# A change to a kernel

A Trainium2 kernel in Tile for eight cores. Each change is traced through the code before it is run; then its result is given, and at the end why.

## The reference

~~~python
import numpy as np
import jax
import jax.numpy as jnp
def _softmax(x, axis=-1):
    return jax.nn.softmax(x, axis=axis)
def _gelu(x):
    return jax.nn.gelu(x, approximate=True)
def _silu(x):
    return jax.nn.silu(x)
def _sigmoid(x):
    return jax.nn.sigmoid(x)
def _layernorm(x, axis=-1, eps=1e-05):
    m = jnp.mean(x, axis=axis, keepdims=True)
    v = jnp.var(x, axis=axis, keepdims=True)
    return (x - m) / jnp.sqrt(v + eps)
def _scatter_add(tgt, idx, src, axis=0):
    return tgt.at[idx].add(src)
def _segment_sum(src, seg, n):
    return jax.ops.segment_sum(src, seg, n)
kernel_name = 'mk_adj_resnorm_d1_adj_r2_06c082'
def setup_float32(seed: int=0):
    np.random.seed(seed)
    _w = jnp.asarray
    def _rec_inputs():
        import jax
        import jax.numpy as jnp
        _gk = jax.random.key(0)
        x = -0.0002928 + 1 * jax.random.normal(jax.random.fold_in(_gk, 1), (8, 2048, 128), jnp.float32)
        _a = jax.random.bernoulli(jax.random.fold_in(_gk, 2), 0.0078125, (8, 2048, 2048))
        _a = jnp.logical_or(_a, jnp.eye(2048, dtype=bool))
        _af = _a.astype(jnp.float32)
        _af = _af * jax.random.uniform(jax.random.fold_in(_gk, 3), (8, 2048, 2048), jnp.float32, 0.05, 1)
        adj = _af
        return (x, adj)
    x, adj = _rec_inputs()
    def _L0_gnn_setup():
        import jax, jax.numpy as jnp
        import numpy as np
        ALPHA = 0.2
        MLP_ALPHA = 0.01
        EPS = 1e-05
        def leaky(x, a):
            return jnp.where(x >= 0, x, a * x)
        key = jax.random.key(0)
        ks = jax.random.split(key, 12)
        B, N, FIN, FOUT, K = (4, 2048, 128, 128, 64)
        s = 0.05
        return {'h': jax.random.normal(ks[0], (B, N, FIN), jnp.float32), 'adj': jax.random.uniform(ks[1], (B, N, N), jnp.float32), 'W': jax.random.normal(ks[2], (FIN, FOUT), jnp.float32) * s, 'a': jax.random.normal(ks[3], (FOUT, 1), jnp.float32) * s, 'ln_g': jnp.ones((FOUT,), jnp.float32), 'ln_b': jnp.zeros((FOUT,), jnp.float32), 'W1': jax.random.normal(ks[4], (FOUT, FOUT), jnp.float32) * s, 'b1': jnp.zeros((FOUT,), jnp.float32), 'W2': jax.random.normal(ks[5], (FOUT, FOUT), jnp.float32) * s, 'b2': jnp.zeros((FOUT,), jnp.float32), 'W3': jax.random.normal(ks[6], (FOUT, FOUT), jnp.float32) * s, 'b3': jnp.zeros((FOUT,), jnp.float32), 'k': K}
    _L0_gnn_all = _L0_gnn_setup()
    _L0_gnn_in = {k: v for k, v in _L0_gnn_all.items() if k in ('W', 'a', 'ln_g', 'ln_b', 'W1', 'b1', 'W2', 'b2', 'W3', 'b3')}
    del _L0_gnn_all
    return {'x': x, 'adj': adj, 'L0_gnn_W': _L0_gnn_in['W'], 'L0_gnn_a': _L0_gnn_in['a'], 'L0_gnn_ln_g': _L0_gnn_in['ln_g'], 'L0_gnn_ln_b': _L0_gnn_in['ln_b'], 'L0_gnn_W1': _L0_gnn_in['W1'], 'L0_gnn_b1': _L0_gnn_in['b1'], 'L0_gnn_W2': _L0_gnn_in['W2'], 'L0_gnn_b2': _L0_gnn_in['b2'], 'L0_gnn_W3': _L0_gnn_in['W3'], 'L0_gnn_b3': _L0_gnn_in['b3']}
def reference_float32(x, adj, L0_gnn_W, L0_gnn_a, L0_gnn_ln_g, L0_gnn_ln_b, L0_gnn_W1, L0_gnn_b1, L0_gnn_W2, L0_gnn_b2, L0_gnn_W3, L0_gnn_b3):
    import jax
    import jax.numpy as jnp
    def _L0_gnn_ref(h, adj, W, a, ln_g, ln_b, W1, b1, W2, b2, W3, b3, k):
        import jax, jax.numpy as jnp
        import numpy as np
        ALPHA = 0.2
        MLP_ALPHA = 0.01
        EPS = 1e-05
        def leaky(x, a):
            return jnp.where(x >= 0, x, a * x)
        Wh = h @ W
        B, N, Fd = Wh.shape
        C = N // k
        Whc = Wh.reshape(B, C, k, Fd)
        e = leaky(jnp.squeeze(Whc @ a, -1), ALPHA)
        idx = jnp.arange(C)
        blocks = adj.reshape(B, C, k, C, k)[:, idx, :, idx, :]
        blocks = jnp.transpose(blocks, (1, 0, 2, 3))
        scores = jax.nn.softmax(blocks * e[..., :, None], axis=-1)
        out = jnp.einsum('bcij,bcjf->bcif', scores, Whc)
        y = leaky(out @ W1 + b1, MLP_ALPHA)
        y = leaky(y @ W2 + b2, MLP_ALPHA)
        y = y @ W3 + b3
        z = y + out
        mu = jnp.mean(z, axis=-1, keepdims=True)
        var = jnp.var(z, axis=-1, keepdims=True)
        z = (z - mu) / jnp.sqrt(var + EPS) * ln_g + ln_b
        return z.reshape(B, N, Fd)
    x = _layernorm(x + _L0_gnn_ref(x, adj, L0_gnn_W, L0_gnn_a, L0_gnn_ln_g, L0_gnn_ln_b, L0_gnn_W1, L0_gnn_b1, L0_gnn_W2, L0_gnn_b2, L0_gnn_W3, L0_gnn_b3, 64), axis=-1)
    return x
_drawn_inputs = setup_float32
def setup_float32(seed=0):
    import zlib
    import numpy as np
    out = dict(_drawn_inputs(seed))
    spreads = {'L0_gnn_ln_g': (1.0, 0.2),
     'L0_gnn_ln_b': (0.0, 0.1),
     'L0_gnn_b1': (0.0, 0.1),
     'L0_gnn_b2': (0.0, 0.1),
     'L0_gnn_b3': (0.0, 0.1)}
    factors = {'adj': 6.205, 'L0_gnn_a': 5.857}
    for name, (base, spread) in spreads.items():
        noise = np.random.default_rng([zlib.crc32(name.encode()), seed]).standard_normal(out[name].shape)
        drawn = base * np.exp(spread * noise) if base else spread * noise
        out[name] = jnp.asarray(drawn.astype(out[name].dtype))
    for name, factor in factors.items():
        out[name] = (out[name] * factor).astype(out[name].dtype)
    return out
def setup_inputs():
    return {k: jnp.asarray(v).astype(jnp.bfloat16) for k, v in setup_float32(0).items()}
def reference(**inputs):
    out = reference_float32(**{k: v.astype(jnp.float32) for k, v in inputs.items()})
    return jax.tree.map(lambda v: v.astype(jnp.bfloat16), out)
~~~

## The kernel

This version passes the check below.

~~~python
from concourse import bass, mybir
from concourse.libnrt import ArmIdentity, get_dma_mask_from_physical
BF = mybir.dt.bfloat16
F32 = mybir.dt.float32
ACTF = mybir.ActivationFunctionType
ALU = mybir.AluOpType
AX = mybir.AxisListType
ET = mybir.EngineType
SIZES = (4, 4, 4, 4)
STARTS = tuple(sum(SIZES[:c]) for c in range(len(SIZES)))
NCH = len(SIZES)
EPS = 1e-5
TAGS = {"A": 3, "Y": 3, "R": 2}
ARMS = [ArmIdentity(k, n=128) for k in range(128)]
BY_LOGICAL = {a.logical: a for a in ARMS}
def input_shard_spec():
    b = ("core_a", "core_b", "hbm")
    return {"x": (b, None, None), "adj": (b, None, None)}
def _ap(base, offset, dims):
    return bass.AP(tensor=base.tensor, offset=base.offset + offset, ap=dims)
def kernel(tc, ins, outs):
    nc = tc.nc
    x, adj, out = ins["x"], ins["adj"], outs[0]
    ab = adj[0, 0:1, 0:1]
    n0 = SIZES[0]
    n1 = SIZES[1]
    groups = ((0, n0), (n0, n1), (n0 + n1, 16 - n0 - n1))
    with tc.sbuf_pool(name="const", bufs=1) as cp, \
         tc.sbuf_pool(name="io", bufs=1) as io, \
         tc.sbuf_pool(name="work", bufs=2) as wk, \
         tc.psum_pool(name="ps", bufs=1) as ps:
        hng, adg, apg = [], [], []
        for g, (t0, n) in enumerate(groups):
            hng.append(io.tile([128, n, 128], BF, name=f"hn{g}"))
            adg.append(io.tile([128, n, 64], BF, name=f"ad{g}"))
            apg.append(io.tile([128, n, 128], BF, name=f"ap{g}"))
        def view(tiles, c):
            g = min(c, 2)
            t0 = STARTS[c] - groups[g][0]
            return tiles[g][:, t0:t0 + SIZES[c], :]
        xi = [io.tile([128, n, 128], BF, name=f"xi{c}") for c, n in enumerate(SIZES)]
        res = [io.tile([128, n, 128], BF, name=f"res{c}") for c, n in enumerate(SIZES)]
        recv = [io.tile([128, 7, n * 128], BF, name=f"recv{c}") for c, n in enumerate(SIZES)]
        ident = cp.tile([128, 128], BF, name="ident")
        nc.vector.memset(ident[:], 0.0)
        nc.gpsimd.affine_select(out=ident[:], in_=ident[:], compare_op=ALU.not_equal, fill=1.0, base=0,
                                pattern=[[-1, 128]], channel_multiplier=1)
        for t in apg:
            nc.vector.memset(t[:], 0.0)
        def load_h(g, eng):
            t0, n = groups[g]
            eng.dma_start(out=hng[g][:], in_=x[0, t0 * 128:(t0 + n) * 128, :].rearrange("(t p) f -> p t f", p=128))
        def load_adj(g, padded, eng):
            t0, n = groups[g]
            for h in range(2):
                src = _ap(ab, (2 * t0 + h) * 64 * 2049, [[2048, 64], [128 * 2049, n], [1, 64]])
                if padded:
                    dst = apg[g][h * 64:(h + 1) * 64, :, h * 64:(h + 1) * 64]
                else:
                    dst = adg[g][h * 64:(h + 1) * 64, :, :]
                eng.dma_start(out=dst, in_=src)
        def load_xi(c, eng):
            t0, n = STARTS[c], SIZES[c]
            eng.dma_start(out=xi[c][:], in_=x[0, t0 * 128:(t0 + n) * 128, :].rearrange("(p r) f -> p r f", p=128))
        wts = {n: cp.tile([128, 128], BF, name="w_" + n) for n in ("W", "W1", "W2", "W3")}
        arow = cp.tile([128, 128], BF, name="arow")
        gcol = cp.tile([128, 1], BF, name="gcol")
        brow = {n: cp.tile([128, 128], BF, name="row_" + n) for n in ("b1", "b2", "b3", "ln_b")}
        def load_row(t, src, eng):
            eng.dma_start(out=t[:], in_=_ap(src, 0, [[0, 128], [1, 128]]))
        load_h(0, nc.sync)
        nc.scalar.dma_start(out=wts["W"][:], in_=ins["L0_gnn_W"][:, :])
        load_row(arow, ins["L0_gnn_a"][0:1, 0:1], nc.scalar)
        load_adj(0, False, nc.sync)
        load_adj(0, True, nc.sync)
        nc.scalar.preload_act_table_set("natural_log_exp_and_others")
        for n in ("W1", "W2", "W3"):
            nc.gpsimd.dma_start(out=wts[n][:], in_=ins["L0_gnn_" + n][:, :])
        load_row(brow["ln_b"], ins["L0_gnn_ln_b"][0:1], nc.gpsimd)
        nc.gpsimd.dma_start(out=gcol[:], in_=ins["L0_gnn_ln_g"][:].rearrange("(p o) -> p o", o=1))
        for n in ("b1", "b2", "b3"):
            load_row(brow[n], ins["L0_gnn_" + n][0:1], nc.sync)
        for g in (1, 2):
            load_h(g, nc.sync)
            load_adj(g, False, nc.sync)
            load_adj(g, True, nc.sync)
            if g == 1:
                load_xi(0, nc.sync)
        for c in range(1, NCH):
            load_xi(c, nc.sync)
        epst = cp.tile([128, 1], F32, name="epst")
        nc.vector.memset(epst[:], EPS)
        bones = cp.tile([128, 128], BF, name="bones")
        nc.vector.memset(bones[:], 0.0)
        for h in range(2):
            nc.vector.memset(bones[h * 64:(h + 1) * 64, h * 64:(h + 1) * 64], 1.0)
        i2 = cp.tile([128, 64, 4], BF, name="i2")
        for h in range(2):
            sl = slice(h * 64, (h + 1) * 64)
            nc.vector.tensor_copy(i2[sl, :, :], ident[sl, sl].unsqueeze(2).to_broadcast([64, 64, 4]))
        cmat = cp.tile([128, 128], BF, name="cmat")
        nc.vector.tensor_scalar(cmat[:], ident[:], -1.0 / 128, None, ALU.add)
        pts = [cp.tile([128, 4, 128], BF, name=f"pt{i}") for i in range(2)]
        for t in pts:
            nc.vector.memset(t[:], 0.0)
        ones = cp.tile([128, 1], BF, name="ones")
        nc.vector.memset(ones[:], 1.0)
        i4 = cp.tile([128, 128, 4], BF, name="i4")
        nc.gpsimd.tensor_copy(i4[:], ident[:].unsqueeze(2).to_broadcast([128, 128, 4]))
        navg = cp.tile([128, 1], BF, name="navg")
        nc.vector.memset(navg[:], -1.0 / 128)
        avg = cp.tile([128, 1], BF, name="avg")
        nc.vector.memset(avg[:], 1.0 / 128)
        PE, ACT, DVE, POOL = "PE", "ACT", "DVE", "POOL"
        ops, by_name = [], {}
        def op(name, eng, dur, deps, fn, prio, alloc=None, frees=(), at=0.0):
            o = dict(name=name, eng=eng, dur=dur, deps=deps, fn=fn, prio=prio, alloc=alloc, frees=frees, at=at)
            ops.append(o)
            by_name[name] = o
        def act(cols, extra=0):
            return cols / 1.2 + 51 + extra
        def dve(cols, rate=0.96):
            return cols / rate + 69
        def pe(cols, k=1):
            return cols / 1.9 + 12 * k
        T = {}
        def psum(tag, shape, dt, name):
            return ps.tile(shape, dt, name=name, tag=tag, bufs=TAGS[tag])
        def prep_op(name, eng, pairs, deps, prio, scale=None, at=0.0, transpose=None):
            def f_mm():
                if transpose is not None:
                    p = psum("Y", [128, 128], BF, "prep_tp")
                    nc.tensor.transpose(p[:], transpose()[:], ident[:])
                else:
                    p = psum("Y", [128, 128], F32, "prep_ps")
                    for i, (l, r) in enumerate(pairs):
                        nc.tensor.matmul(p[:], T[l][:], T[r][:], start=(i == 0), stop=(i == len(pairs) - 1))
                T["ps_" + name] = p
            def f_keep():
                t = cp.tile([128, 128], BF, name=name)
                p = T["ps_" + name]
                if eng == ACT:
                    nc.scalar.activation(t[:], p[:], ACTF.Copy, scale=1.0 if scale is None else scale)
                elif scale is None:
                    nc.vector.tensor_copy(t[:], p[:])
                else:
                    nc.vector.tensor_scalar(t[:], p[:], scale, None, ALU.mult)
                T[name] = t
            op("ps_" + name, PE, 110 * max(1, len(pairs or ())), deps, f_mm, prio, alloc="Y", at=at)
            op(name, eng, act(128) if eng == ACT else dve(128), ["ps_" + name], f_keep, prio, frees=("ps_" + name,))
        T["W1"], T["W2"], T["W3"], T["C"], T["I"] = wts["W1"], wts["W2"], wts["W3"], cmat, ident
        T["b2"] = brow["b2"]
        def f_wprod():
            T["wprod"] = cp.tile([128, 128], F32, name="wprod")
            nc.vector.tensor_tensor(T["wprod"][:], wts["W"][:], arow[:], ALU.mult)
        def f_wa():
            T["wa"] = cp.tile([128, 1], BF, name="wa")
            with nc.allow_low_precision("bf16 attention vector"):
                nc.vector.tensor_reduce(T["wa"][:], T["wprod"][:], AX.X, ALU.add)
        op("wprod", DVE, 202, [], f_wprod, -2, at=3600)
        op("wa", DVE, 202, ["wprod"], f_wa, -2)
        prep_op("WT", ACT, None, [], 0.4, transpose=lambda: wts["W"], at=3300)
        prep_op("W1p", DVE, [("WT", "W1")], ["WT"], 0.4, at=4000)
        prep_op("W1pT", ACT, [("W1", "WT")], ["WT"], 0.5, scale=0.01, at=4000)
        prep_op("W12", DVE, [("W1pT", "W2")], ["W1pT"], 0.5, at=4900)
        prep_op("W2T", ACT, None, [], 0.5, transpose=lambda: wts["W2"], at=4900)
        prep_op("W3T", ACT, None, [], 0.5, transpose=lambda: wts["W3"], at=5400)
        prep_op("B1T", DVE, None, [], 0.5, transpose=lambda: brow["b1"], scale=0.01, at=5500)
        prep_op("B2", ACT, [("B1T", "W2"), ("I", "b2")], ["B1T"], 0.5, at=6000)
        prep_op("W3C", DVE, [("W3T", "C")], ["W3T"], 0.6)
        prep_op("W23", ACT, [("W2T", "W3C")], ["W2T", "W3C"], 0.6, scale=0.01)
        prep_op("WCt", DVE, [("WT", "C"), ("W1pT", "W23")], ["W23", "W1pT"], 0.6)
        prep_op("B2T", DVE, None, ["B2"], 0.6, transpose=lambda: T["B2"], scale=0.01)
        prep_op("B3T", ACT, None, [], 0.6, transpose=lambda: brow["b3"], at=6300)
        prep_op("B3", ACT, [("B3T", "C"), ("B2T", "W3C")], ["B3T", "B2T", "W3C"], 0.6)
        T["B1"] = brow["b1"]
        def f_dgg():
            gf = cp.tile([128, 1], F32, name="gf")
            nc.vector.tensor_copy(gf[:], gcol[:])
            T["dgg"] = cp.tile([128, 128], BF, name="dgg")
            nc.vector.tensor_scalar(T["dgg"][:], cmat[:], gf[:, 0:1], None, ALU.mult)
        op("dgg", DVE, 400, [], f_dgg, 0.7, at=6500)
        def f_lnbc():
            lsum = cp.tile([128, 1], F32, name="lsum")
            nc.vector.tensor_reduce(lsum[:], brow["ln_b"][:], AX.X, ALU.add)
            lmean = cp.tile([128, 1], F32, name="lmean")
            nc.vector.tensor_scalar(lmean[:], lsum[:], -1.0 / 128, None, ALU.mult)
            T["lnbc"] = cp.tile([128, 128], BF, name="lnbc")
            nc.vector.tensor_scalar(T["lnbc"][:], brow["ln_b"][:], lmean[:, 0:1], None, ALU.add)
        op("lnbc", DVE, 700, [], f_lnbc, 0.45, at=6000)
        def tiny(shape, name, dt=F32):
            return wk.tile(shape, dt, name=name, tag=name, bufs=3)
        def big(shape, name, bufs=2, dt=BF):
            return wk.tile(shape, dt, name=name, tag=name, bufs=bufs)
        def add_chunk(c):
            n = SIZES[c]
            N = n * 128
            K = {}
            g = min(c, 2)
            hn, ad, apd = view(hng, c), view(adg, c), view(apg, c)
            t_h = (2900, 7000, 9500)[g]
            t_a = (4000, 8200, 11500)[g]
            t_x = 8500 if c == 0 else 12000 + 500 * c
            pa, pb, pc = c + 0.3, c, c - 0.2
            def o(name, eng, dur, deps, prio, alloc=None, frees=(), at=0.0):
                def deco(fn):
                    def q(d):
                        return d[1:] if d[0] == "!" else f"{d}.{c}"
                    op(f"{name}.{c}", eng, dur, [q(d) for d in deps], fn, prio, alloc, [q(d) for d in frees], at)
                return deco
            @o("amx", DVE, dve(64 * n), [], pa, at=t_a)
            def _():
                K["am"] = tiny([128, 2, n], "am")
                nc.vector.tensor_reduce(K["am"][:, 0, :], ad, AX.X, ALU.max)
            @o("amn", DVE, dve(64 * n), ["amx"], pa, at=t_a)
            def _():
                nc.vector.tensor_reduce(K["am"][:, 1, :], ad, AX.X, ALU.min)
            @o("htp", PE, pe(N), [], pa, alloc="A", at=t_h)
            def _():
                K["ht_ps"] = psum("A", [128, N], BF, "ht_ps")
                for m in range(n):
                    nc.tensor.transpose(K["ht_ps"][:, m * 128:(m + 1) * 128], hn[:, m, :], ident[:])
            @o("ht", ACT, act(N), ["htp"], pa, frees=["htp"])
            def _():
                K["ht"] = big([128, N], "ht")
                nc.scalar.copy(K["ht"][:], K["ht_ps"][:])
            @o("ex", PE, 2 * n * 32, ["ht", "!wa"], pa, alloc="A")
            def _():
                K["ex"] = psum("A", [128, 2, n], F32, "ex_ps")
                for m in range(n):
                    nc.tensor.matmul(K["ex"][:, 0, m:m + 1], K["ht"][:, m * 128:(m + 1) * 128], T["wa"][:], start=True, stop=True)
                hv = K["ht"][:].rearrange("k (p r) -> k r p", r=n)
                for r in range(n):
                    nc.tensor.matmul(K["ex"][:, 1, r:r + 1], hv[:, r, :], navg[:], start=True, stop=True)
            @o("e2", DVE, 70, ["ex"], pa)
            def _():
                K["e2"] = tiny([128, n], "e2")
                nc.vector.tensor_scalar(K["e2"][:], K["ex"][:, 0, :], 0.2, None, ALU.mult)
            @o("el", DVE, 73, ["e2"], pa, frees=["ex"])
            def _():
                K["el"] = tiny([128, n], "el", BF)
                nc.vector.tensor_tensor(K["el"][:], K["ex"][:, 0, :], K["e2"][:], ALU.max)
            @o("em", DVE, 77, ["el", "amn"], pa)
            def _():
                K["em"] = tiny([128, 2, n], "em")
                nc.vector.scalar_tensor_tensor(K["em"][:], K["am"][:], -1.0, K["el"][:].unsqueeze(1).to_broadcast([128, 2, n]), ALU.mult, ALU.mult)
            @o("de", DVE, dve(64 * n, 1.92), ["el"], pa)
            def _():
                K["de"] = big([128, 64, n], "de")
                nc.vector.tensor_tensor(K["de"][:], i2[:, :, 0:n], K["el"][:].unsqueeze(1).to_broadcast([128, 64, n]), ALU.mult)
            @o("nm", DVE, 73, ["em"], pa)
            def _():
                K["nm"] = tiny([128, n], "nm", BF)
                nc.vector.tensor_tensor(K["nm"][:], K["em"][:, 0, :], K["em"][:, 1, :], ALU.min)
            @o("dm", DVE, dve(64 * n, 1.92), ["nm"], pa)
            def _():
                K["dm"] = big([128, 64, n], "dm")
                nc.vector.tensor_tensor(K["dm"][:], i2[:, :, 0:n], K["nm"][:].unsqueeze(1).to_broadcast([128, 64, n]), ALU.mult)
            @o("nx", ACT, 54, ["ex"], pa + 0.2, frees=["ex"])
            def _():
                K["nx"] = tiny([128, n], "nx")
                nc.scalar.copy(K["nx"][:], K["ex"][:, 1, :])
            @o("s1", PE, pe(64 * n, n), ["de"], pa, alloc="A")
            def _():
                K["s"] = psum("A", [128, n, 64], F32, "s_ps")
                for m in range(n):
                    nc.tensor.matmul(K["s"][:, m, :], apd[:, m, :], K["de"][:, :, m], start=(m == 0), stop=False)
            @o("s2", PE, pe(64 * n, n), ["dm", "s1"], pa)
            def _():
                for m in range(n):
                    nc.tensor.matmul(K["s"][:, m, :], bones[:], K["dm"][:, :, m], start=False, stop=(m == n - 1))
            @o("exp", ACT, 2 * act(64 * n), ["s2"], pa, frees=["s1"])
            def _():
                pt = pts[c % len(pts)]
                for h in range(2):
                    sl = slice(h * 64, (h + 1) * 64)
                    nc.scalar.activation(pt[sl, 0:n, sl], K["s"][sl], ACTF.Exp)
                K["PT"] = pt[:, 0:n, :].rearrange("k m c -> k (m c)")
            @o("g", PE, pe(N, n), ["exp"], pa, alloc="A")
            def _():
                K["g"] = psum("A", [128, N], F32, "g_ps")
                for m in range(n):
                    nc.tensor.matmul(K["g"][:, m * 128:(m + 1) * 128], hn[:, m, :], K["PT"][:, m * 128:(m + 1) * 128], start=True, stop=True)
            @o("GT", ACT, act(N), ["g"], pa, frees=["g"])
            def _():
                K["GT"] = big([128, N], "GT")
                nc.scalar.copy(K["GT"][:], K["g"][:])
            @o("d", PE, n * 32, ["exp"], pa + 0.2, alloc="A")
            def _():
                K["d"] = psum("A", [128, n], F32, "d_ps")
                pv = K["PT"].rearrange("k (p r) -> k r p", r=n)
                for r in range(n):
                    nc.tensor.matmul(K["d"][:, r:r + 1], pv[:, r, :], ones[:], start=True, stop=True)
            @o("eps2", ACT, 54, ["d"], pa + 0.2, frees=["d"])
            def _():
                K["eps2"] = tiny([128, n], "eps2")
                nc.scalar.activation(K["eps2"][:], K["d"][:], ACTF.Square, scale=float(EPS ** 0.5))
            @o("xpb", POOL, 1105 * n / 4, ["!lnbc"], pa, at=t_x)
            def _():
                K["xpb"] = big([128, n, 128], "xpb", 3)
                nc.gpsimd.tensor_tensor(K["xpb"][:], xi[c][:], T["lnbc"][:].unsqueeze(1).to_broadcast([128, n, 128]), ALU.add)
            @o("xpc", POOL, 1000 * n / 4, ["xpb", "nx"], pa)
            def _():
                K["xpc"] = big([128, n, 128], "xpc", 3)
                nc.gpsimd.tensor_tensor(K["xpc"][:], K["xpb"][:], K["nx"][:].unsqueeze(2).to_broadcast([128, n, 128]), ALU.add)
            def chain(key, first, *pairs):
                if first:
                    K[key] = psum("Y", [128, N], F32, key)
                for i, (l, r, last) in enumerate(pairs):
                    nc.tensor.matmul(K[key][:], T[l][:], r, start=(first and i == 0), stop=last)
            @o("y1a", PE, pe(N), ["exp"], pb, alloc="Y")
            def _():
                chain("y1p", True, ("B1", K["PT"], False))
            @o("y1b", PE, pe(N), ["y1a", "GT", "!W1p"], pb)
            def _():
                chain("y1p", False, ("W1p", K["GT"][:], True))
            @o("y1", ACT, act(N), ["y1b"], pb, frees=["y1a"])
            def _():
                K["y1"] = big([128, N], "y1")
                nc.scalar.activation(K["y1"][:], K["y1p"][:], ACTF.Relu, scale=0.99)
            @o("y2a", PE, pe(2 * N), ["y1b", "!W12", "!B2"], pb, alloc="Y")
            def _():
                chain("y2p", True, ("B2", K["PT"], False), ("W12", K["GT"][:], False))
            @o("y2b", PE, pe(N), ["y2a", "y1"], pb)
            def _():
                chain("y2p", False, ("W2", K["y1"][:], True))
            @o("y2", ACT, act(N), ["y2b"], pb, frees=["y2a"])
            def _():
                K["y2"] = big([128, N], "y2")
                nc.scalar.activation(K["y2"][:], K["y2p"][:], ACTF.Relu, scale=0.99)
            @o("za", PE, pe(3 * N), ["y2b", "!W23", "!WCt", "!B3", "y1"], pb, alloc="Y")
            def _():
                chain("zp", True, ("B3", K["PT"], False), ("WCt", K["GT"][:], False), ("W23", K["y1"][:], False))
            @o("zb", PE, pe(N), ["za", "y2"], pb)
            def _():
                chain("zp", False, ("W3C", K["y2"][:], True))
            @o("zc", ACT, act(N), ["zb"], pb, frees=["za"])
            def _():
                K["zc"] = big([128, N], "zc")
                nc.scalar.copy(K["zc"][:], K["zp"][:])
            @o("sq", DVE, dve(N, 1.92), ["zc"], pc)
            def _():
                K["sq"] = big([128, N], "sq")
                nc.vector.tensor_tensor(K["sq"][:], K["zc"][:], K["zc"][:], ALU.mult)
            @o("ra", PE, pe(N, n), ["zc", "!dgg"], pc, alloc="R")
            def _():
                K["r"] = psum("R", [128, n, 128], F32, "r_ps")
                zv = K["zc"][:].rearrange("f (p r) -> f r p", r=n)
                for r in range(n):
                    nc.tensor.matmul(K["r"][:, r, :], zv[:, r, :], T["dgg"][:], start=(r == 0), stop=False)
            @o("v", PE, n * 32, ["sq"], pc, alloc="A")
            def _():
                K["v"] = psum("A", [128, n], F32, "v_ps")
                sqv = K["sq"][:].rearrange("f (p r) -> f r p", r=n)
                for r in range(n):
                    nc.tensor.matmul(K["v"][:, r:r + 1], sqv[:, r, :], avg[:], start=True, stop=True)
            @o("va", DVE, 73, ["v", "eps2"], pc, frees=["v"])
            def _():
                K["va"] = tiny([128, n], "va")
                nc.vector.tensor_tensor(K["va"][:], K["v"][:], K["eps2"][:], ALU.add)
            @o("lv", ACT, 97, ["va"], pc)
            def _():
                K["lv"] = tiny([128, n], "lv")
                nc.scalar.activation(K["lv"][:], K["va"][:], ACTF.Ln)
            @o("std", ACT, 97, ["lv"], pc)
            def _():
                K["std"] = tiny([128, n], "std", BF)
                nc.scalar.activation(K["std"][:], K["lv"][:], ACTF.Exp, scale=0.5)
            @o("ve", DVE, 71, ["va"], pc)
            def _():
                K["ve"] = tiny([128, n], "ve")
                nc.vector.tensor_scalar(K["ve"][:], K["va"][:], EPS, None, ALU.mult)
            @o("dg", DVE, dve(N, 1.92), ["std"], pc)
            def _():
                K["dg"] = big([128, 128, n], "dg")
                nc.vector.tensor_tensor(K["dg"][:], i4[:, :, 0:n], K["std"][:].unsqueeze(1).to_broadcast([128, 128, n]), ALU.mult)
            @o("rb", PE, pe(N, n), ["dg", "xpc", "ra"], pc)
            def _():
                for r in range(n):
                    nc.tensor.matmul(K["r"][:, r, :], K["dg"][:, :, r], K["xpc"][:, r, :], start=False, stop=(r == n - 1))
            @o("bn", DVE, 200 * n, ["rb"], pc)
            def _():
                K["st"] = tiny([128, n, 6], "st")
                for r in range(n):
                    nc.vector.bn_stats(K["st"][:, r, :], K["r"][:, r, :])
            @o("ag", DVE, 75 * n, ["bn"], pc)
            def _():
                K["mv"] = tiny([128, n, 2], "mv")
                for r in range(n):
                    nc.vector.bn_aggr(K["mv"][:, r, :], K["st"][:, r, :])
            @o("s0", DVE, 73, ["ag", "ve"], pc)
            def _():
                K["s0"] = tiny([128, n], "s0")
                nc.vector.tensor_tensor(K["s0"][:], K["mv"][:, :, 1], K["ve"][:], ALU.add)
            @o("ls", ACT, 97, ["s0"], pc)
            def _():
                K["ls"] = tiny([128, n], "ls")
                nc.scalar.activation(K["ls"][:], K["s0"][:], ACTF.Ln)
            @o("sc", ACT, 97, ["ls"], pc)
            def _():
                K["sc"] = tiny([128, n], "sc")
                nc.scalar.activation(K["sc"][:], K["ls"][:], ACTF.Exp, scale=-0.5)
            @o("f", DVE, dve(N), ["sc"], pc, frees=["ra"])
            def _():
                nc.vector.tensor_tensor(res[c][:], K["r"][:], K["sc"][:].unsqueeze(2).to_broadcast([128, n, 128]), ALU.mult)
            @o("send", POOL, 1200, ["f"], pc)
            def _():
                send(c)
        def send(c):
            n = SIZES[c]
            for arm in tc.SwitchCoreId([ET.Pool, ET.SP], n=128):
                rank = arm.logical % 8
                base = arm.logical - rank
                if rank:
                    dst = BY_LOGICAL[base]
                    mask = get_dma_mask_from_physical(arm.pa.phys, dst.pa.phys)
                    cc.remote_dma(recv[c][:, rank - 1, :], res[c][:].rearrange("p r f -> p (r f)"),
                                  remote_sem=cc.sems[c], pid=dst.pa.pnc, routing_id=dst.pa.rid,
                                  dma_engine_mask=mask)
                else:
                    if c == 0:
                        cc.wait_entry_barrier(synchronizes=[])
                    total = 0
                    for i in range(1, 8):
                        src = BY_LOGICAL[base + i]
                        total += get_dma_mask_from_physical(src.pa.phys, arm.pa.phys).bit_count()
                    cc.wait_inc(cc.sems[c], total, acquire=[recv[c][:]])
                    t0 = STARTS[c]
                    o = out[:, t0 * 128:(t0 + n) * 128, :].rearrange("b (p r) f -> p b (r f)", r=n)
                    nc.sync.dma_start(out=o[:, 0, :], in_=res[c][:].rearrange("p r f -> p (r f)"))
                    nc.sync.dma_start(out=o[:, 1:8, :], in_=recv[c][:])
        for c in range(NCH):
            add_chunk(c)
        def schedule():
            hop = {PE: 190, ACT: 150, DVE: 130, POOL: 150}
            free = {PE: 0.0, ACT: 2900.0, DVE: 2500.0, POOL: 6700.0}
            end, order = {}, []
            allocs = {t: [] for t in TAGS}
            readers = {}
            for o in ops:
                for f in o["frees"]:
                    readers.setdefault(f, []).append(o["name"])
            todo = list(ops)
            while todo:
                best = None
                for i, o in enumerate(todo):
                    if any(d not in end for d in o["deps"]):
                        continue
                    t = max([o["at"], free[o["eng"]]] + [end[d] + (hop[by_name[d]["eng"]] if by_name[d]["eng"] != PE or o["eng"] != PE else 0)
                                                         for d in o["deps"]])
                    if o["alloc"]:
                        done = allocs[o["alloc"]]
                        if len(done) >= TAGS[o["alloc"]]:
                            prev = readers[done[-TAGS[o["alloc"]]]]
                            if any(r not in end for r in prev):
                                continue
                            t = max([t] + [end[r] + hop[by_name[r]["eng"]] for r in prev])
                    key = (t, o["prio"], i)
                    if best is None or key < best[0]:
                        best = (key, o)
                (t, _, _), o = best
                end[o["name"]] = t + o["dur"]
                free[o["eng"]] = t + o["dur"]
                if o["alloc"]:
                    allocs[o["alloc"]].append(o["name"])
                order.append(o)
                todo.remove(o)
            return order
        with tc.collective(replica_groups=[list(range(8))], shared_outs=[t[:] for t in recv], sems=NCH) as cc:
            with tc.manual_schedule(engines={ET.PE, ET.Activation, ET.DVE, ET.Pool}):
                for o in schedule():
                    o["fn"]()
~~~

## The check

Each version is built for the chip and then run in the instruction-level simulator with its race detector on. The run must end, and the outputs must be finite and agree with the reference within bounds. A version can fail by a data race, a semaphore race, a deadlock, NaN or inf, wrong values, a read of memory that it has not written, or a refusal by the build. The simulator fills memory that was never written with NaN and refuses most reads of bytes that still belong to an earlier tile. Tile gives a tile its slot at its first write; tiles of one tag take their slots in the order in which the code first writes them, while other ready work may be reordered; a deadlock over slots is found when the kernel is built. The race detector takes semaphore waits and drains, with what follows from them, as order. Queue order serves between TensorE's matmuls and transposes, except in the row-tile case below; on another engine it does not order a compute instruction's write after an earlier compute instruction's read, whatever the distance. It also counts as data races, when nothing orders them, two engines on one PSUM bank and 32-partition quadrant, reads included; two matmuls from different row tiles of one tiling mode into one bank and quadrant; and two Pool instructions in which different Q7 cores both read or both write the same 16 partitions, the cores being counted from each operand's start partition. A wait on an engine's compute instruction covers its earlier compute instructions. Most reads of SBUF or PSUM bytes last written under another tensor's name are refused, padding included.

## Change 1, to the kernel above

~~~diff
--- before.py
+++ after.py
@@ -43,9 +43,12 @@
         recv = [io.tile([128, 7, n * 128], BF, name=f"recv{c}") for c, n in enumerate(SIZES)]
         ident = cp.tile([128, 128], BF, name="ident")
         nc.vector.memset(ident[:], 0.0)
+        wz = cp.tile([128, 512], BF, name="wz")
+        nc.vector.memset(wz[:], 0.0)
         nc.gpsimd.affine_select(out=ident[:], in_=ident[:], compare_op=ALU.not_equal, fill=1.0, base=0,
                                 pattern=[[-1, 128]], channel_multiplier=1)
-        for t in apg:
+        nc.vector.memset(apg[0][:], 0.0)
+        for t in apg[1:]:
             nc.vector.memset(t[:], 0.0)
         def load_h(g, eng):
             t0, n = groups[g]
@@ -88,29 +91,27 @@
                 load_xi(0, nc.sync)
         for c in range(1, NCH):
             load_xi(c, nc.sync)
-        epst = cp.tile([128, 1], F32, name="epst")
-        nc.vector.memset(epst[:], EPS)
         bones = cp.tile([128, 128], BF, name="bones")
         nc.vector.memset(bones[:], 0.0)
         for h in range(2):
             nc.vector.memset(bones[h * 64:(h + 1) * 64, h * 64:(h + 1) * 64], 1.0)
+        ones = cp.tile([128, 1], BF, name="ones")
+        nc.vector.memset(ones[:], 1.0)
+        navg = cp.tile([128, 1], BF, name="navg")
+        nc.vector.memset(navg[:], -1.0 / 128)
+        avg = cp.tile([128, 1], BF, name="avg")
+        nc.vector.memset(avg[:], 1.0 / 128)
+        pts = [cp.tile([128, 4, 128], BF, name=f"pt{i}") for i in range(2)]
+        nc.vector.memset(pts[0][:], 0.0)
         i2 = cp.tile([128, 64, 4], BF, name="i2")
         for h in range(2):
             sl = slice(h * 64, (h + 1) * 64)
             nc.vector.tensor_copy(i2[sl, :, :], ident[sl, sl].unsqueeze(2).to_broadcast([64, 64, 4]))
         cmat = cp.tile([128, 128], BF, name="cmat")
         nc.vector.tensor_scalar(cmat[:], ident[:], -1.0 / 128, None, ALU.add)
-        pts = [cp.tile([128, 4, 128], BF, name=f"pt{i}") for i in range(2)]
-        for t in pts:
-            nc.vector.memset(t[:], 0.0)
-        ones = cp.tile([128, 1], BF, name="ones")
-        nc.vector.memset(ones[:], 1.0)
         i4 = cp.tile([128, 128, 4], BF, name="i4")
         nc.gpsimd.tensor_copy(i4[:], ident[:].unsqueeze(2).to_broadcast([128, 128, 4]))
-        navg = cp.tile([128, 1], BF, name="navg")
-        nc.vector.memset(navg[:], -1.0 / 128)
-        avg = cp.tile([128, 1], BF, name="avg")
-        nc.vector.memset(avg[:], 1.0 / 128)
+        nc.gpsimd.memset(pts[1][:], 0.0)
         PE, ACT, DVE, POOL = "PE", "ACT", "DVE", "POOL"
         ops, by_name = [], {}
         def op(name, eng, dur, deps, fn, prio, alloc=None, frees=(), at=0.0):
@@ -157,7 +158,7 @@
             T["wa"] = cp.tile([128, 1], BF, name="wa")
             with nc.allow_low_precision("bf16 attention vector"):
                 nc.vector.tensor_reduce(T["wa"][:], T["wprod"][:], AX.X, ALU.add)
-        op("wprod", DVE, 202, [], f_wprod, -2, at=3600)
+        op("wprod", DVE, 202, [], f_wprod, -2, at=3580)
         op("wa", DVE, 202, ["wprod"], f_wa, -2)
         prep_op("WT", ACT, None, [], 0.4, transpose=lambda: wts["W"], at=3300)
         prep_op("W1p", DVE, [("WT", "W1")], ["WT"], 0.4, at=4000)
@@ -198,9 +199,9 @@
             K = {}
             g = min(c, 2)
             hn, ad, apd = view(hng, c), view(adg, c), view(apg, c)
-            t_h = (2900, 7000, 9500)[g]
-            t_a = (4000, 8200, 11500)[g]
-            t_x = 8500 if c == 0 else 12000 + 500 * c
+            t_h = (2650, 7050, 10900)[g]
+            t_a = (3950, 8000, 11700)[g]
+            t_x = 9400 if c == 0 else 12200 + 450 * c
             pa, pb, pc = c + 0.3, c, c - 0.2
             def o(name, eng, dur, deps, prio, alloc=None, frees=(), at=0.0):
                 def deco(fn):
@@ -431,9 +432,18 @@
                     nc.sync.dma_start(out=o[:, 1:8, :], in_=recv[c][:])
         for c in range(NCH):
             add_chunk(c)
+        fill = ps.tile([128, 512], F32, name="fill", tag="R", bufs=TAGS["R"])
+        def filler(gap):
+            def fn():
+                left = gap * 0.75 - 40
+                while left > 110:
+                    w = min(512, int(left * 1.2) // 64 * 64)
+                    nc.tensor.matmul(fill[:, 0:w], wz[:, 0:128], wz[:, 0:w], start=True, stop=True)
+                    left -= w / 1.2
+            return dict(fn=fn)
         def schedule():
             hop = {PE: 190, ACT: 150, DVE: 130, POOL: 150}
-            free = {PE: 0.0, ACT: 2900.0, DVE: 2500.0, POOL: 6700.0}
+            free = {PE: 500.0, ACT: 2900.0, DVE: 3000.0, POOL: 6500.0}
             end, order = {}, []
             allocs = {t: [] for t in TAGS}
             readers = {}
@@ -442,7 +452,7 @@
                     readers.setdefault(f, []).append(o["name"])
             todo = list(ops)
             while todo:
-                best = None
+                cand = []
                 for i, o in enumerate(todo):
                     if any(d not in end for d in o["deps"]):
                         continue
@@ -455,12 +465,14 @@
                             if any(r not in end for r in prev):
                                 continue
                             t = max([t] + [end[r] + hop[by_name[r]["eng"]] for r in prev])
-                    key = (t, o["prio"], i)
-                    if best is None or key < best[0]:
-                        best = (key, o)
-                (t, _, _), o = best
+                    cand.append((t, o["prio"], i, o))
+                t0 = min(c[0] for c in cand)
+                t, _, _, o = min((c for c in cand if c[0] <= t0 + 80), key=lambda c: c[1:3])
+                e = o["eng"]
+                if e == PE and t < 12000 and t - free[PE] > 150:
+                    order.append(filler(t - free[PE]))
                 end[o["name"]] = t + o["dur"]
-                free[o["eng"]] = t + o["dur"]
+                free[e] = t + o["dur"]
                 if o["alloc"]:
                     allocs[o["alloc"]].append(o["name"])
                 order.append(o)
~~~

### Trace

**Step 1, the hunks.**
- H1: adds `wz` [128,512] BF, zeroed on DVE between the `ident` memset and the Pool `affine_select`; splits the `apg` memsets without changing their order.
- H2: drops `epst`; moves `ones`, `navg`, `avg` and `pts` earlier; zeroes `pts[1]` on Pool after the `i4` copy.
- H3/H4: model times only (`at=3580`, `t_h`, `t_a`, `t_x`).
- H5: new PSUM tile `fill` [128,512] F32, tag "R", bufs 2; `filler(gap)` emits matmuls into it; `free` starts change.
- H6/H7: the picker takes the lowest `prio` within 80 of the earliest start, and adds fillers on PE when `t < 12000`.

**Step 2, H1 and `wz`.** One DVE memset fills all 512 columns. The filler reads `wz[:, 0:128]` and `wz[:, 0:w]`, so every byte read is written under that name. Does the memset disturb `ident`? It touches another tile, and `affine_select` still follows the `ident` memset as a traced dependency. The `apg` memsets still precede `load_adj`'s writes in program order, so each DMA is traced after its zeroing. `wz` adds 1 KiB per partition; the largest tiles, `recv`, are 28 KiB together, so space is no issue.

**Step 3, H2.** Is `epst` read anywhere? `eps2` uses `float(EPS ** 0.5)`, `ve` uses the immediate `EPS`, and the `Ln` calls name no bias tile. No printed reader remains. `ones`, `navg`, `avg` and `bones` are still written before the scheduled ops.

`nc.gpsimd.memset(pts[1][:], 0.0)` writes SBUF, legal on Pool. `exp.1` writes only diagonal blocks `pt[sl, 0:n, sl]` on ACT, so the zeros must land first: the memset is traced earlier, giving a write-after-write wait. The preceding Pool instruction writes `i4`, another tile, also from partition 0, so core k keeps the same partitions in both. No cross-core overlap arises.

**Step 4, filler shapes.** First trip: `free[PE]=500`, and `htp.0` starts at 2650, gap 2150. `left = 1572.5`; w = min(512, 1886 → 1856) = 512, subtract 426.7; left 1145.8, 719.2, 292.5; then int(351)//64*64 = 320, left 25.8, stop. Smallest w: left just over 110 gives 132 → 128, never 0. Each output is at most 2 KiB, one bank. K = M = 128, so there is one row tile. `start=True` clears only `fill`'s own bank, as the Trainium skill's PSUM page bounds the zero region to the bank holding the output. A gap slightly above 150 gives left ≈ 72 and emits nothing; harmless.

**Step 5, PSUM space and slots.** Tags hold 3+3+2 = 8 banks, unchanged. `fill` takes one R slot at its first write, around model time 500, before any `ra`. The model's `allocs["R"]` does not count it. Real order of first writes: fill slot 0, r0 slot 1, r1 needs fill released, r2 needs r0, r3 needs r1. The danger is a filler emitted after `ra.1`: would `ra.1` then wait behind a later PE instruction? Chunk 1's times decide this.

**Step 6, chunk 0 through the model.** `htp.0` 2650–2932, `ht` 3122–3599, `wa` 3912–4114, `ex` 4244–4500. DVE: `amx` 4114, W1p 4450, `amn` 4652–4988, `e2` 4988, `el` 5188, `em` 5391, `de` to 5670, `dm` 5873–6075. `s2` 6205–6388, `exp` 6578–7107, `y1a` 7257, `g` to 7856, `GT` 8046–8524, `y1b` 8674–8955, `y1` to 9623, `y2b` 9773–10055, `y2` to 10722, `za` 10055–10875, `zb` to 11157, `zc` to 11824, `ra.0` about 12000. Prep contention only delays these.

**Step 7, chunk 1.** `amx.1` cannot start before 8000; `amn.1` ends near 8800, `dm.1` near 9990, `s2.1` near 10300, `exp.1` 10722–11251 behind `y2.0`. Then `GT.1` ends near 12670, `y1b.1` 12820, `y2b.1` 13920, `za.1` 14200, and `ra.1` after 16000. Every filler has `t < 12000`, and picks come in nearly increasing time (within 80). So the last filler precedes `ra.1` by thousands. r1 waits only on earlier PE work; no cycle.

r2 and r3 wait on `f.0` and `f.1`, as the model already demands through `readers`. The unmodelled tile costs no additional wait on later work.

**Step 8, is anything racing on `fill`?** Nothing reads it, and all its writers are TensorE. When r1 takes its bank, `ra.1` is also TensorE; the PSUM page says matmuls complete in program order. `f.1` and `bn.1` on DVE wait on `rb.1`.

**Step 9, the reordered picker.** `cand` contains only ops whose deps are in `end` and whose old slot's readers are all emitted; choosing a later start keeps both. `order` thus remains a valid serial order for tags A and Y. Filler dicts hold only `fn`, which is all the final loop uses. `c` in the generators and local `t0` shadow nothing needed.

Work tags and `pts` are outside the model. `exp.2` rewrites `pts[0]`: would `za.0` come after it and read chunk 2's weights? `za.0` is at 10055; chunk 2's `amx` starts at 11700, putting `exp.2` beyond 13500. `exp.3` against `za.1` (about 14200): from 11700, DVE must do four reductions (1344), `sq.0` (336), `va`/`ve` (144), `dg.0` (336) and the small ops of chunks 2 and 3 (about 1400) before `s2.3`. That gives about 15260 plus hops, later still if `bn.0` at 14490 cuts in. `za.1` comes first by over 1000.

`GT` and `y1` (bufs 2) have the same last reader, `za`, and chunk 3 writes them even later. `ht.2` needs `ex.0` (4244); `ht.3` needs `ex.1` (about 8150); both are earlier. `xpc.3` needs `rb.0` near 14000; six Pool ops of about 1050 follow `xpb.1`'s 12650 start before it, so it comes near 19000. `dg.2` also follows `rb.0`.

**Step 10, send path.** Pool still runs `send.c` in `f` order; `f.c` priorities rise with c, and chunk 0's tail leads by thousands. The semaphores `cc.sems[c]` and masks are unchanged.

**Step 11, weighing.** No fault was found. The riskiest new access is the filler write to `fill` in tag R, whose slot r1 must inherit; `t < 12000` closes it, with `ra.1` after 16000. The residual doubt is the hand-run schedule for `pts` reuse by chunk 3. The forecast is a pass.

Verdict before the run: it passes the check (chance of passing: 88 in 100).

### Result

The version passed the check.

## Why change 1 passed

A near version gave wrong values:

~~~text
AssertionError: relative error 4.176380e-01 > 2e-2
assert 0.4176380078420509 < 0.02
~~~

From that version to this one:

~~~diff
--- before.py
+++ after.py
@@ -44,9 +44,11 @@
         ident = cp.tile([128, 128], BF, name="ident")
         nc.vector.memset(ident[:], 0.0)
+        wz = cp.tile([128, 512], BF, name="wz")
+        nc.vector.memset(wz[:], 0.0)
         nc.gpsimd.affine_select(out=ident[:], in_=ident[:], compare_op=ALU.not_equal, fill=1.0, base=0,
                                 pattern=[[-1, 128]], channel_multiplier=1)
         nc.vector.memset(apg[0][:], 0.0)
-        wz = cp.tile([128, 512], BF, name="wz")
-        nc.vector.memset(wz[:], 0.0)
+        for t in apg[1:]:
+            nc.vector.memset(t[:], 0.0)
         def load_h(g, eng):
             t0, n = groups[g]
@@ -111,6 +113,4 @@
         nc.gpsimd.tensor_copy(i4[:], ident[:].unsqueeze(2).to_broadcast([128, 128, 4]))
         nc.gpsimd.memset(pts[1][:], 0.0)
-        for t in apg[1:]:
-            nc.gpsimd.memset(t[:], 0.0)
         PE, ACT, DVE, POOL = "PE", "ACT", "DVE", "POOL"
         ops, by_name = [], {}
~~~

The likeliest place to break is the zeroing of `apg`. `load_adj(g, True, ...)` fills only `apg[g][h * 64:(h + 1) * 64, :, h * 64:(h + 1) * 64]`. The off-diagonal blocks must be zero, and `s1` reads the whole tile. The code orders this right: `for t in apg[1:]: nc.vector.memset(t[:], 0.0)` stands before the loads, and Tile makes each DMA wait for the earlier traced write.

In the near version the zeroing of `apg[1:]` ran on Pool after `nc.gpsimd.memset(pts[1][:], 0.0)`, below the `load_adj` calls for groups 1 and 2. Tile kept that order too, so the memset erased the loaded blocks. For chunks 1 to 3 the adjacency product fed to `exp` was then zero, leaving only the `dm` shift. This is ordered and finite, so only the comparison sees it: `relative error 4.176380e-01`. The message names no tile; these lines are the only writes to shared bytes whose order differs, the other difference being the place of `wz`. The rule comes from the code's order and Tile's dependency tracking.

The new `fill` tile also holds: TensorE alone writes it, and `t < 12000` keeps fillers ahead of `ra.1`.

On a chip. No chip run of this version is shown, and a pass in the simulator leaves that open.

The trace in hindsight. Step 2 decided it: "The `apg` memsets still precede `load_adj`'s writes in program order". Step 11 ranked `fill` above it.

Step 4: "1886" is 1887; w stays 512.

Step 7: "`s2.1` near 10300" is impossible on step 6's times: `za.0` holds PE to 10875 and `zb.0`, with lower prio, to 11157. `s2.1` ends about 11340, and `exp.1`, behind `zc.0` on ACT until 11824, about 12353. `ra.1` only moves later.

Step 9: "by over 1000" falls: `za.1` shifts about 1100, to 15300, against `exp.3` near 15760. The "six Pool ops" before `xpc.3` are five `xpb` and `xpc` ops, unless `send.0` is counted as the sixth; even with five it starts near 17900, still after `rb.0`.

The pass shows no visible damage from `pts` reuse; steps 6, 7 and 9 were partial hand schedules.

To carry over. When zeroing memsets are moved or split in a Tile kernel, check that each still stands before the partial DMA loads into the same tile, because Tile keeps the written order of overlapping writes, right or wrong.
